# A change to a kernel

A Trainium2 kernel in Tile. Each change is traced through the code before it is run; then its result is given, and at the end why.

## The inputs

From the reference program:

~~~python
kernel_name = 'mk_conv_seq_d1_conv_nhwc128_f3ea0d'
~~~

The reference program's inputs, by name, type and shape:

~~~text
x: float32 [2, 256, 128, 128]
L0_conv_ln_t_w: float32 [128]
L0_conv_ln_t_b: float32 [128]
L0_conv_t_wi: float32 [384, 128]
L0_conv_t_bi: float32 [384]
L0_conv_t_wo: float32 [128, 128]
L0_conv_t_bo: float32 [128]
L0_conv_ln_f_w: float32 [128]
L0_conv_ln_f_b: float32 [128]
L0_conv_f_wi: float32 [384, 128]
L0_conv_f_bi: float32 [384]
L0_conv_f_wo: float32 [128, 128]
L0_conv_f_bo: float32 [128]
L0_conv_ln_n_w: float32 [128]
L0_conv_ln_n_b: float32 [128]
L0_conv_w1: float32 [512, 128]
L0_conv_b1: float32 [512]
L0_conv_w2: float32 [128, 512]
L0_conv_b2: float32 [128]
~~~

## The kernel

This version passes the check below. Parts that the changes do not touch are left out, as marked.

~~~python
import math
from contextlib import ExitStack
from functools import partial
import concourse.bass as bass
import concourse.tile as tile
from concourse import mybir
from concourse.masks import make_identity
from concourse._compat import with_exitstack
F32 = mybir.dt.float32
BF16 = mybir.dt.bfloat16
I32 = mybir.dt.int32
AF = mybir.ActivationFunctionType
# ... lines 13 to 15 left out
DRAM = bass.MemoryType.DRAM
P = 128
H = 4
D = 32
BAND = 16
EPS = 1e-5
NEG = -1e38
NT = 4
GA = 8
GB = 16
RUN = 32
TURNED = 4
SAFE = 30.0
LIMIT = 60.0
BANK = 512
HALF = P // 2
LARGE = 1e20
EXP_SET = "natural_log_exp_and_others"
class Consts:
    pass
def load_constants(ctx, tc, x, t_wiT, t_woT, f_wiT, f_woT, w1T, w2T, cols, rows):
    nc = tc.nc
    B, T, FB, C = x.shape
    k = Consts()
    k.NI = w1T.shape[1] // P
# ... lines 41 to 67 stand in the diff
    k.ones = const.tile([P, P], F32, name="ones")
    nc.vector.memset(k.ones, 1.0)
    k.ident = const.tile([P, P], F32, name="ident")
    make_identity(nc, k.ident)
    k.mhalf = const.tile([P, NT], F32, name="mhalf")
    nc.vector.memset(k.mhalf, -0.5)
    dram = ctx.enter_context(tc.tile_pool(name="dram", bufs=1, space=DRAM))
    k.x1 = [dram.tile([T, FB, C], F32, name=f"x1_{b}") for b in range(B)]
    return k
def shifted_path(tc, k, x, out):
    nc = tc.nc
    B, T, FB, C = x.shape
    NI = k.NI
    NC_T = T // P
    scale = 1.0 / math.sqrt(D)
    with ExitStack() as ctx:
        gconst = ctx.enter_context(tc.tile_pool(name="gconst", bufs=1))
        xpool = ctx.enter_context(tc.tile_pool(name="gx", bufs=3))
        work = ctx.enter_context(tc.tile_pool(name="gwork", bufs=3))
        small = ctx.enter_context(tc.tile_pool(name="gsmall", bufs=6))
        ps_s = ctx.enter_context(tc.tile_pool(name="gps_s", bufs=2, space=PSUM))
        ps = ctx.enter_context(tc.tile_pool(name="gps", bufs=4, space=PSUM))
        ident_b = gconst.tile([P, P], BF16, name="ident_b")
        nc.vector.tensor_copy(ident_b, k.ident)
# ... lines 92 to 106 left out
        for i in (2, 7):
            t = gconst.tile([P, 1], F32, name=f"bqs{i}")
            nc.vector.tensor_scalar_mul(t, k.cols[:, i : i + 1], scale)
            bqs.append(t)
        def col(i):
            return k.cols[:, i : i + 1]
        def norm_transposed(src, w_col, b_col):
# ... lines 114 to 119 left out
            nc.gpsimd.tensor_scalar(rstd, mv[:, :, 1], EPS, None, ALU.add)
# ... lines 121 to 123 left out
            for i in range(NT):
                nc.vector.tensor_scalar(
                    xh[:, i, :], src(i), mv[:, i, 0:1], rstd[:, i : i + 1], ALU.subtract, ALU.mult
                )
                nc.tensor.transpose(xp[:, i * P : (i + 1) * P], xh[:, i, :], k.ident)
            xnT = work.tile([P, NT * P], F32, name="xnT")
            nc.scalar.activation(xnT, xp, AF.Identity, bias=col(b_col), scale=col(w_col))
            return xnT
        def attention(src, dst, which, banks, mask, exp_after):
            c0 = 5 * which
            xnT = norm_transposed(src, c0, c0 + 1)
            wi, wo = k.wiT[which], k.woT[which]
            qp = ps.tile([P, NT * P], F32, name="qp", tag="ps")
            nc.tensor.matmul(qp, wi[:, 0:C], xnT, start=True, stop=True)
            qT = work.tile([P, NT * P], F32, name="qT")
            nc.scalar.activation(qT, qp, AF.Identity, bias=bqs[which], scale=scale)
            kp = ps.tile([P, NT * P], F32, name="kp", tag="ps")
            nc.tensor.matmul(kp, wi[:, C : 2 * C], xnT, start=True, stop=True)
            kT = work.tile([P, NT * P], F32, name="kT")
            nc.scalar.activation(kT, kp, AF.Identity, bias=col(c0 + 3), scale=1.0)
            vp = ps.tile([P, NT, C], F32, name="vp", tag="ps")
            for i in range(NT):
                nc.tensor.matmul(
                    vp[:, i], xnT[:, i * P : (i + 1) * P], wi[:, 2 * C : 3 * C], start=True, stop=True
# ... lines 148 to 222 left out
            for bi, (_, cols_) in enumerate(banks):
                for c, (ki, n, m, qi) in enumerate(cols_):
                    first = c == 0 or qi >= cols_[c - 1][3] + cols_[c - 1][2]
                    last = c == len(cols_) - 1 or cols_[c + 1][3] >= qi + m
# ... lines 227 to 272 left out
        for b in range(B):
            x1v = k.x1[b].rearrange("t f c -> f t c")
            outv = out[b].rearrange("t f c -> f t c")
            for t0 in range(0, T, GB):
# ... lines 277 to 288 left out
                for g in range(0, GB, NT):
                    cur = x2[:, g : g + NT, :]
                    xnT = norm_transposed(lambda i: cur[:, i, :], 10, 11)
                    hT = work.tile([P, NI, NT * P], F32, name="hT", bufs=2)
# ... lines 293 to 298 left out
                    res = work.tile([P, NT, C], F32, name="res")
# ... lines 300 to 302 left out
                    zp = ps.tile([P, NT, C], F32, name="zp", tag="ps")
# ... lines 304 to 311 left out
def by_rows(t):
    return t.rearrange("p (t i q) -> p i t q", i=NT, q=D)
def by_tile(t):
    return t.rearrange("p (i t q) -> p i t q", i=NT, q=D)
class Group:
    four = None
    def __init__(self, path, src, dst, before=None, store=None):
        self.path, self.src, self.dst = path, src, dst
        self.before, self.store = before, store
    def load(self):
        if self.before is not None:
            self.before()
    def bias(self):
        pass
    def statistics(self):
        path, vector = self.path, self.path.vector
        self.mv = self.means()
        stats = path.small.tile([P, NT, 6], F32, name="stats")
        for i in range(NT):
            vector.bn_stats(stats[:, i, :], self.src()[:, i, :])
        for i in range(NT):
            vector.bn_aggr(self.mv[:, i, :], stats[:, i, :])
    def means(self):
        if self.four is None:
            return self.path.small.tile([P, NT, 2], F32, name="mv", bufs=16)
        if self is self.four.groups[0]:
            self.four.mv = self.path.small.tile([P, NT * NT, 2], F32, name="mvs", bufs=3)
        return self.four.part(self.four.mv, self)
    def root(self):
        path, gpsimd = self.path, self.path.gpsimd
        self.rstd = path.small.tile([P, NT], F32, name="rstd", bufs=16)
        gpsimd.tensor_scalar(self.rstd, self.mv[:, :, 1], EPS, None, ALU.add)
        gpsimd.tensor_tensor(self.rstd, self.rstd, path.k.mhalf, ALU.pow)
    def root_by_scalar(self, to=None):
        path, n = self.path, self.mv.shape[1]
        ln = path.small.tile([P, n], F32, name=f"lnv{n}")
        path.scalar.activation(ln, self.mv[:, :, 1], AF.Ln, bias=path.eps)
        self.root0 = path.small.tile([P, n], F32, name="root0") if to is None else to
        path.scalar.activation(self.root0, ln, AF.Exp, scale=-0.5)
    def root_in_bank(self):
        path = self.path
        self.root_by_scalar(path.ps[path.banks["b2"]][:, 0 : self.mv.shape[1]])
    def refine(self):
        path, vector, y, n = self.path, self.path.vector, self.root0, self.mv.shape[1]
        t = path.small.tile([P, n], F32, name=f"vy{n}")
        vector.scalar_tensor_tensor(t, self.mv[:, :, 1], EPS, y, ALU.add, ALU.mult)
        vector.scalar_tensor_tensor(t, t, -0.5, y, ALU.mult, ALU.mult)
        self.rstd = path.small.tile([P, n], F32, name="rstd" if n == NT else "rstds", bufs=16 if n == NT else 3)
        vector.scalar_tensor_tensor(self.rstd, t, 1.5, y, ALU.add, ALU.mult)
    def normalize(self):
        path, vector = self.path, self.path.vector
        row = D + 1
        run = 5 * row
        xh = path.work.tile([P, NT * run], F32, name="xh", bufs=2)
        self.xh = xh.rearrange("p (t c w) -> p c t w", t=NT, w=row)[:, 0:H, :, 0:D]
        for i in range(NT):
            a = i == NT - 1
            to = i * run - a * row
            vector.tensor_scalar(
                xh[:, to : to + run].rearrange("p (c w) -> p c w", w=row)[:, :, 0:D], self.src(i, a * D),
                self.mv[:, i, 0:1], self.rstd[:, i : i + 1], ALU.subtract, ALU.mult,
            )
    def turn(self):
        path = self.path
        z = path.work.tile([P, H, P], F32, name="z", bufs=2)
        path.vector.transpose(
            z.rearrange("p c (t q) -> p c t q", q=D), self.xh
        )
        self.turned = path.dram.tile([H, D, NT, P], F32, name="turned")
        for i in range(NT):
            path.sync.dma_start(self.turned[:, :, i, :].rearrange("c a x -> a c x"), z[rows_of(i)])
    def fetch(self):
        path = self.path
        self.xnT = path.work.tile([P, NT * P], F32, name="xnT")
        path.sync.dma_start(self.xnT, self.turned.rearrange("c a i x -> (c a) (i x)"))
    def normalize_flat(self):
        path = self.path
        self.xh = path.work.tile([P, NT, P], F32, name="xh", bufs=2)
        for i in range(NT):
# ... lines 391 to 397 stand in the diff
            path.tensor.matmul(
# ... lines 399 to 405 stand in the diff
        pass
    def first_mask(self):
        pass
    def second_half(self):
        pass
    def second_function(self):
        pass
    def second_mask(self):
        pass
    def queries_keys(self):
        pass
    def take_query(self):
        pass
    def take_key(self):
        pass
    def values(self):
        pass
    def take_values(self):
        pass
# ... lines 425 to 434 left out
class Four(Group):
    def __init__(self, path, groups):
        self.path, self.groups = path, groups
        for group in groups:
            group.four = self
    def part(self, tile, group):
        i = self.groups.index(group) * NT
        return tile[:, i : i + NT]
    def refine(self):
        super().refine()
        for group in self.groups:
            group.rstd = self.part(self.rstd, group)
class Attention(Group):
    which = None
    swapped = ()
    place = {}
    def bias(self):
        self.path.gpsimd.tensor_tensor(
            self.dst(), self.src(), self.path.k.orow[self.which].unsqueeze(1).to_broadcast([P, NT, P]), ALU.add
        )
    def queries_keys(self):
        path = self.path
        wf = path.k.wf[self.which]
        self.qp = path.bank([P, NT * P], "qp", self.place.get("qp", path.held.pop("qp", None)))
        product(path, self.qp, wf[:, 0:P], self.xnT)
        self.kp = path.bank([P, NT * P], "kp", self.place.get("kp"))
        product(path, self.kp, wf[:, P : 2 * P], self.xnT)
    def take_query(self):
        path = self.path
        self.qT = path.work.tile([P, NT * P], F32, name="qT")
        path.scalar.activation(self.qT, self.qp, AF.Identity, bias=path.k.bq[self.which], scale=1.0)
    def take_key(self):
        path = self.path
        self.kT = path.work.tile([P, NT * P], F32, name="kT")
        path.scalar.copy(self.kT, self.kp)
    def values(self):
        path = self.path
        wv = path.k.wf[self.which][:, 2 * P : 3 * P]
        self.vp = path.bank([P, NT, P], "vp", self.place.get("vp"))
        for i in range(NT):
            product(path, self.vp[:, i], self.xnT[:, i * P : (i + 1) * P], wv, turn=2 if i in self.swapped else 0)
    def take_values(self):
        path = self.path
        self.v = path.work.tile([P, NT, P], F32, name="v", bufs=4)
        path.scalar.copy(self.v, self.vp)
    def invert(self):
        path = self.path
# ... lines 482 to 484 left out
        path.scalar.activation(self.r0, ln, AF.Exp, scale=-1.0)
# ... lines 486 to 490 left out
        path, vector = self.path, self.path.vector
# ... lines 492 to 503 left out
        path = self.path
# ... lines 505 to 511 left out
def rows_of(h):
    return slice(h * D, (h + 1) * D)
def product(path, out, weights, x, start=True, stop=True, turn=0):
    for c in range(P // D):
        path.tensor.matmul(out[rows_of(c)], weights[:, rows_of((c + turn) % NT)], x, start=start, stop=stop)
class OverTime(Attention):
    which = 0
    swapped = (1, 3)
    early, late = (1, 2), (0, 3)
    def values(self):
        path = self.path
        wv = path.k.wf[self.which][:, 2 * P : 3 * P]
        self.vp = [path.bank([P, 2, P], "vp", self.place.get(f"vp{s}")) for s in range(2)]
        for i in range(NT):
            product(
                path, self.vp[i // 2][:, i % 2], self.xnT[:, i * P : (i + 1) * P], wv, turn=2 if i in self.swapped else 0
            )
    def take_values(self):
        path = self.path
        self.v = path.work.tile([P, NT, P], F32, name="v", bufs=4)
        for s in range(2):
            path.scalar.copy(self.v[:, 2 * s : 2 * s + 2], self.vp[s])
    def first_tiles(self):
        path = self.path
# ... lines 536 to 538 left out
        path = self.path
# ... lines 540 to 553 left out
    def first_weights(self, heads):
        for h in heads:
            self.path.scalar.activation(self.p0[:, :, h], self.s0[h], AF.Exp)
# ... lines 557 to 560 left out
        path = self.path
# ... lines 562 to 565 left out
    def mask_first(self):
        self.mask(self.p0[:, :, :, 0:P])
# ... lines 568 to 570 left out
    def add(self, s):
        self.path.gpsimd.tensor_tensor(self.p1[:, s, :, 1], self.p1[:, s, :, 0], self.p0[:, s, :, P : 2 * P], ALU.add)
    def weigh(self):
        path, v = self.path, self.v
        rp = path.bank([P, 2, 2, P], "rp", self.place.get("rp"))
        for n in range(2):
            for h in range(H):
                w = self.p1[:, :, h, 1] if n else self.p0[:, :, h, 0:P]
                path.tensor.matmul(rp[rows_of(h), :, n], path.k.ones[:, 0:D], w, start=True, stop=True)
        op = path.bank([P, 2, 2 * P], "op", self.place.get("op"))
        for s in range(2):
            for h in range(H):
                r = rows_of(h)
                path.tensor.matmul(op[r, s, :], v[:, 2 * s, r], self.p0[:, s, h], start=True, stop=False)
            for h in range(H):
                r = rows_of(h)
# ... lines 587 to 595 left out
def time_scores(old, new):
    if new is not None:
        new.first_tiles()
    if old is not None:
        old.second_tiles()
    for kind, h, s, e in TIME_ORDER:
        if kind == "s" and old is not None:
            old.second_scores(int(h), int(s), int(e) * HALF)
        if kind == "f" and new is not None:
            new.first_scores(int(h), int(s), int(e) * HALF)
class OverBands(Attention):
# ... lines 607 to 609 left out
    def scores(self, heads):
        path = self.path
        self.sp = {h: path.bank([P, NT * P], "sp") for h in heads}
        for i in range(NT):
            for e in range(2):
                keys = slice(e * HALF, (e + 1) * HALF)
                a = i * P + e * (HALF - BAND)
                q = slice(a, a + HALF + BAND)
                for h in heads:
                    r = rows_of(h)
# ... lines 620 to 623 left out
    def first_function(self):
        path = self.path
        for h in range(H - self.by_vector, H):
            sp = self.sp[h].rearrange("p (i q) -> p i q", i=NT)
            path.vector.scalar_tensor_tensor(
                sp, sp, LIMIT, path.band.unsqueeze(1).to_broadcast([P, NT, P]), ALU.min, ALU.add
# ... lines 630 to 633 left out
        path = self.path
# ... lines 635 to 644 left out
    def weigh(self):
        path = self.path
        path.held = {name: path.turn_of_bank() for name in self.follow}
        self.rp = path.bank([P, NT * P], "rp")
        for h in range(H):
            path.tensor.matmul(
                self.rp[rows_of(h), :], path.k.ones[:, 0:D], self.p[:, h].rearrange("p i q -> p (i q)"),
                start=True, stop=True,
            )
        self.op = path.bank([P, NT * P], "op")
        for i in range(NT):
            c = slice(i * P, (i + 1) * P)
            for h in range(H):
# ... lines 658 to 663 stand in the diff
            self.dst(), self.src(), path.k.rows[:, 2:3, :].to_broadcast([P, NT, P]), ALU.add
        )
    def hidden(self, js):
        path = self.path
        for j in js:
            self.hp[j] = path.bank([P, NT * P], "hp")
            product(path, self.hp[j], path.k.w1f[:, j * P : (j + 1) * P], self.xnT)
    def gelus(self, js):
        path = self.path
        for j in js:
            path.scalar.activation(
                by_rows(self.hT[:, j, :]), by_tile(self.hp[j]), AF.Gelu,
                bias=path.k.b1[:, j : j + 1], scale=1.0,
            )
    def first_half(self):
        self.hp = {}
        self.hT = self.path.work.tile([P, self.path.k.NI, NT * P], F32, name="hT", tag="h", bufs=2)
        self.hidden((0, 1))
    def first_function(self):
        self.gelus((0, 1))
    def second_half(self):
        self.hidden((2, 3))
    def second_function(self):
# ... lines 687 to 701 stand in the diff
        self.tc, self.engine = tc, engine
    def __getattr__(self, name):
        emit = getattr(self.engine, name)
        def pinned(*args, **kwargs):
            return self.tc.keep_in_program_order(emit(*args, **kwargs))
        return pinned
class BoundedPath:
    def __init__(self, ctx, tc, k):
        self.tc, self.nc, self.k = tc, tc.nc, k
        self.xpool = ctx.enter_context(tc.tile_pool(name="xpool", bufs=3))
        self.work = ctx.enter_context(tc.tile_pool(name="work", bufs=3))
        self.small = ctx.enter_context(tc.tile_pool(name="small", bufs=6))
        ps = ctx.enter_context(tc.tile_pool(name="ps", bufs=1, space=PSUM))
        self.ps = [ps.tile([P, BANK], F32, name=f"bank{i}", tag=f"bank{i}") for i in range(8)]
        self.next_bank = 0
        self.inputs = 0
        self.held = {}
        self.banks = dict(zip(("a1", "a2", "b0", "b3", "a0", "a3", "b1", "b2"), range(8)))
# ... lines 720 to 726 stand in the diff
        self.tests = once.tile([P, 6], F32, name="tests")
        self.eps = once.tile([P, 1], F32, name="eps")
        tc.nc.vector.memset(self.eps, EPS)
        self.band = once.tile([P, P], F32, name="band")
        tc.nc.gpsimd.memset(self.band, 0.0)
        for s in (1, -1):
            tc.nc.gpsimd.affine_select(
                out=self.band, in_=self.band, compare_op=ALU.is_ge, fill=-1e30, base=BAND,
                pattern=[[-s, P]], channel_multiplier=s,
# ... lines 736 to 739 left out
    def bank(self, shape, name, i=None):
        flat = self.ps[self.turn_of_bank() if i is None else i][:, 0 : math.prod(shape[1:])]
        if len(shape) == 2:
            return flat
        names = "abc"[: len(shape) - 1]
        sizes = dict(zip(names, shape[1:]))
        return flat.rearrange(f"p ({' '.join(names)}) -> p {' '.join(names)}", **sizes)
    @staticmethod
    def of_times(ap, i, f):
        o = ap.shape[0] // P
        return ap.rearrange("(o t q) f c -> o q t f c", o=o, q=D)[i % o][:, :, f]
    @staticmethod
    def of_bands(ap, a, n):
        return ap[a : a + n].rearrange("t (m q) c -> q (t m) c", q=D)
    def quad(self, held, name, bufs):
        held[name] = self.xpool.tile([P, NT, NT, P], F32, name=name, tag=name, bufs=bufs)
    def input_quad(self, held):
        self.inputs += 1
        if self.inputs % 5 == 0:
            held["x"] = self.k.x0
        else:
            self.quad(held, "x", 4)
    @staticmethod
    def longer(quad, i, a):
        return quad.rearrange("p s t c -> p (s t c)")[:, i * P - a : (i + 1) * P + D - a]
    def groups(self, x, out):
        nc, k = self.nc, self.k
        B, T, FB, C = x.shape
        NC_T = T // P
        for b in range(B):
            for f0 in range(0, FB, GA):
                held = {}
                def load(g, f0=f0, b=b, held=held):
                    if b == f0 == 0:
                        held["x"] = k.x0
                        return
                    if g == 0:
                        self.input_quad(held)
                    f = f0 + g // NC_T * NT
                    self.sync.dma_start(held["x"][rows_of(g)], self.of_times(x[b], g, slice(f, f + NT)))
                def store(g, f0=f0, b=b, held=held):
                    for i in range(NT if g % 2 else 0):
                        f = f0 + i // NC_T * NT + g
                        self.sync.dma_start(
                            self.of_times(k.x1[b], i, slice(f - 1, f + 1)), held["res"][rows_of(i), :, g - 1 : g + 1]
                        )
                def part(name, g, i=None, a=0, held=held):
                    if name == "res" and name not in held:
                        self.quad(held, "res", 2)
                    if i is not None:
                        return self.longer(held[name], i * NT + g, a)
                    return held[name][:, :, g]
                for g in range(NT):
                    yield OverTime(self, partial(part, "x", g), partial(part, "res", g), partial(load, g), partial(store, g))
        for b in range(B):
            for r0 in range(0, T, RUN):
                run = []
                for t0 in range(r0, r0 + RUN, GB):
                    held = {}
                    def load(g, t0=t0, b=b, held=held):
                        if g == 0:
                            self.input_quad(held)
                            self.quad(held, "x2", 2 * RUN // GB)
                        self.sync.dma_start(
                            held["x"][rows_of(g)].rearrange("q g t c -> q (g t) c"),
# ... lines 805 to 814 stand in the diff
                            self.quad(held, "res", 2)
                        if i is not None:
                            return self.longer(held[name], g * NT + i, a)
                        return held[name][:, g]
                    run += [(g, part, load, store) for g in range(NT)]
                for g, part, load, _ in run:
                    yield OverBands(self, partial(part, "x", g), partial(part, "x2", g), partial(load, g))
                for g, part, _, store in run:
# ... lines 823 to 831 stand in the diff
        wf = self.once.tile([P, 3 * C], F32, name=f"wf{a}")
        col = k.cols[:, 5 * a : 5 * a + 1]
        engine.tensor_scalar(wf[:, 0:C], k.wiT[a][:, 0:C], col, 1.0 / math.sqrt(D), ALU.mult, ALU.mult)
# ... lines 835 to 873 stand in the diff
        vector.tensor_tensor(gk, gq, gk, ALU.mult)
        for h in range(H):
            r = rows_of(h)
            vector.tensor_reduce(self.tests[r, 3 * a : 3 * a + 1], gk[r, r], AX.X, ALU.add)
        for j, w in ((1, k.wf[a][:, 2 * C : 3 * C]), (2, k.woT[a])):
            self.scalar.activation(gq, w, AF.Square, accum_out=self.tests[:, 3 * a + j : 3 * a + j + 1])
    def verdict(self):
        vector, C = self.vector, P
        tp = self.bank([P, 6], "tp")
        self.tensor.matmul(tp, self.k.ones, self.tests, start=True, stop=True)
        ok = self.once.tile([P, 6], F32, name="ok")
        for a in range(2):
            vector.tensor_scalar(
                ok[:, 3 * a : 3 * a + 1], tp[:, 3 * a : 3 * a + 1], SAFE * SAFE / (C * (C + 1)), None, ALU.is_le
            )
            vector.tensor_scalar(
                ok[:, 3 * a + 1 : 3 * a + 3], tp[:, 3 * a + 1 : 3 * a + 3], LARGE, None, ALU.is_le
            )
        allok = self.once.tile([P, 1], F32, name="allok")
# ... lines 893 to 928 stand in the diff
            if 0 <= n < len(groups):
                for name in names:
                    getattr(groups[n], name)()
        def at(n, kind):
            return 0 <= n < len(groups) and isinstance(groups[n], kind)
        def do_at(n, kind, *names):
            if at(n, kind):
                do(n, *names)
        for i in range(len(groups) - 2):
            if at(i, OverBands) and at(i + 2, OverBands):
                groups[i].follow = ("yp", "qp")
        run0 = [i for i in range(len(groups)) if at(i, OverBands)][: RUN // NT]
# ... lines 941 to 953 stand in the diff
            old, new = (groups[i] if at(i, OverTime) else None for i in (n, n + 1))
            if bands[2] and feeds[1]:
# ... lines 956 to 972 stand in the diff
            if new is not None:
                new.first_weights(new.early[:1])
            if old is not None:
                old.second_weights(old.early)
                old.mask_second()
                old.add(0)
# ... lines 979 to 1019 stand in the diff
                new.first_weights(new.late)
            if bands[2] or turn:
                do(n - 2, "output", "finish")
            if n == len(groups):
                self.bounded = self.nc.values_load(self.flag[0:1, 0:1], min_val=0, max_val=1)
            do(n - 1, "divide")
            if bands[2] or turn:
                do_at(n + 5, FeedForward, "statistics")
            if not turn:
                do(n, "second_half", "second_function")
            if n in run0:
                do(n, "bias")
            if not bands[2] and old is None:
                do_at(n, FeedForward, "bias")
                do_at(n + A, OverBands, "bias")
                if at(n - 1, FeedForward) and at(n - 2, OverBands):
                    do_at(n + A - 1, OverBands, "statistics", "root")
                if not turn:
# ... lines 1038 to 1050 stand in the diff
            if n == ff[2]:
                self.verdict()
            do_at(n, OverTime, "bias")
            if new is not None:
                new.mask_first()
# ... lines 1056 to 1071 stand in the diff
        path.run(x, out)
        return path.bounded
@with_exitstack
def conv_seq_kernel(
    ctx: ExitStack,
    tc: tile.TileContext,
    x: bass.AP,
    t_wiT: bass.AP,
    t_woT: bass.AP,
# ... lines 1081 to 1083 left out
    w2T: bass.AP,
    cols: bass.AP,
    rows: bass.AP,
    out: bass.AP,
):
    k = load_constants(ctx, tc, x, t_wiT, t_woT, f_wiT, f_woT, w1T, w2T, cols, rows)
# ... lines 1090 to 1092 left out
def kernel(**inputs):
# ... lines 1094 to 1097 left out
    C = a["x"].shape[-1]
# ... lines 1099 to 1101 left out
    columns += [a["ln_n_w"], a["ln_n_b"], *a["b1"].reshape(-1, C)]
    arrays = {
        "x": a["x"],
        "t_wiT": a["t_wi"].T,
        "t_woT": a["t_wo"].T,
        "f_wiT": a["f_wi"].T,
        "f_woT": a["f_wo"].T,
        "w1T": a["w1"].T,
        "w2T": a["w2"].T,
        "cols": np.stack(columns, axis=1),
        "rows": np.stack([a["t_bo"], a["f_bo"], a["b2"]]),
# ... lines 1113 to 1115 left out
    args = [
        nc.dram_tensor(k, v.shape, mybir.dt.from_np(v.dtype), kind="ExternalInput").ap()
        for k, v in arrays.items()
    ]
    args.append(nc.dram_tensor("out", a["x"].shape, F32, kind="ExternalOutput").ap())
# ... lines 1121 to 1124 left out
~~~

## The check

Each version is built for the chip and then run in the instruction-level simulator with its race detector on. The run must end, and the outputs must be finite and agree with the reference within bounds. A version can fail by a data race, a semaphore race, a deadlock, NaN or inf, wrong values, a read of memory that it has not written, or a refusal by the build. The simulator fills memory that was never written with NaN and refuses most reads of bytes that still belong to an earlier tile. Tile gives a tile its slot at its first write; tiles of one tag take their slots in the order in which the code first writes them, while other ready work may be reordered; a deadlock over slots is found when the kernel is built.

## Change 1, to the kernel above

~~~diff
--- before.py
+++ after.py
@@ -41,27 +41,27 @@
     const = ctx.enter_context(tc.tile_pool(name="const", bufs=1))
     k.const = const
     sync, scalar = InOrder(tc, nc.sync), InOrder(tc, nc.scalar)
-    k.cols = const.tile([P, 16], F32, name="cols_sb")
-    scalar.dma_start(k.cols, cols)
     k.x0 = const.tile([P, NT, NT, C], F32, name="x0")
-    def tokens(g, n):
+    def tokens(g, n, queues):
         for i in range(NT):
             f = i // (T // P) * NT + g
-            sync.dma_start(k.x0[rows_of(i), :, g : g + n], BoundedPath.of_times(x[0], i, slice(f, f + n)))
+            queues[i % 2].dma_start(k.x0[rows_of(i), :, g : g + n], BoundedPath.of_times(x[0], i, slice(f, f + n)))
     def weight(src, n, name):
         t = const.tile([P, n], F32, name=name)
         scalar.dma_start(t, src)
         return t
-    tokens(0, 1)
+    tokens(0, 1, (sync, scalar))
+    k.cols = const.tile([P, 16], F32, name="cols_sb")
+    sync.dma_start(k.cols, cols)
     t_wi = weight(t_wiT, 3 * C, "t_wiT_sb")
     scalar.preload_act_table_set(EXP_SET)
-    tokens(1, 1)
+    tokens(1, 1, (sync, sync))
     k.wiT = (t_wi, weight(f_wiT, 3 * C, "f_wiT_sb"))
     k.woT = (weight(t_woT, C, "t_woT_sb"), weight(f_woT, C, "f_woT_sb"))
     k.rows = const.tile([P, 3, C], F32, name="rows_sb")
     for i in range(3):
         sync.dma_start(k.rows[:, i, :], rows[i : i + 1, :].partition_broadcast(P).squeeze(1))
-    tokens(2, 2)
+    tokens(2, 2, (sync, sync))
     k.w1T = weight(w1T, k.NI * P, "w1T_sb")
     k.w2T = const.tile([P, k.NI, C], F32, name="w2T_sb")
     scalar.dma_start(k.w2T, w2T.rearrange("(j p) c -> p j c", p=P))
@@ -391,7 +391,7 @@
             path.vector.tensor_scalar(
                 self.xh[:, i], self.src()[:, i], self.mv[:, i, 0:1], self.rstd[:, i : i + 1], ALU.subtract, ALU.mult
             )
-    def turn_by_tensor(self, bank):
+    def turn_by_tensor(self, bank, engine):
         path = self.path
         self.turned = path.bank([P, NT, NT, D], "turn", bank)
         for i in range(NT):
@@ -399,7 +399,8 @@
                 self.turned[:, i].rearrange("p i q -> p (i q)"), self.xh[:, i], path.k.ident, start=True, stop=True
             )
         self.xnT = path.work.tile([P, NT * P], F32, name="xnT")
-        path.scalar.copy(self.xnT.rearrange("p (i t q) -> p t i q", i=NT, q=D), self.turned)
+        to = self.xnT.rearrange("p (i t q) -> p t i q", i=NT, q=D)
+        (engine.copy if engine is path.scalar else engine.tensor_copy)(to, self.turned)
     def first_half(self):
         pass
     def first_function(self):
@@ -658,6 +659,7 @@
                 r = rows_of(h)
                 path.tensor.matmul(self.op[r, c], self.v[:, i, r], self.p[:, h, i, :], start=True, stop=True)
 class FeedForward(Group):
+    last = False
     def bias(self):
         path = self.path
         path.gpsimd.tensor_tensor(
@@ -687,15 +689,25 @@
         self.gelus((2, 3))
     def weigh(self):
         path, NI = self.path, self.path.k.NI
-        self.zp = path.bank([P, NT, P], "zp")
+        if self.last:
+            zp = [path.bank([P, P], "zp") for i in range(NT)]
+        else:
+            self.zp = path.bank([P, NT, P], "zp")
+            zp = [self.zp[:, i] for i in range(NT)]
+        self.zps = zp
         for i in range(NT):
             for j in range(NI):
                 product(
-                    path, self.zp[:, i], self.hT[:, j, i * P : (i + 1) * P], path.k.w2T[:, j, :],
+                    path, zp[i], self.hT[:, j, i * P : (i + 1) * P], path.k.w2T[:, j, :],
                     start=(j == 0), stop=(j == NI - 1),
                 )
     def divide(self):
-        self.path.vector.tensor_tensor(self.dst(), self.zp, self.dst(), ALU.add)
+        if self.last:
+            for i in range(NT):
+                dst = self.dst()[:, i]
+                self.path.vector.tensor_tensor(dst, self.zps[i], dst, ALU.add)
+        else:
+            self.path.vector.tensor_tensor(self.dst(), self.zp, self.dst(), ALU.add)
         self.store()
 class InOrder:
     def __init__(self, tc, engine):
@@ -720,7 +732,7 @@
         self.tensor, self.vector = InOrder(tc, tc.nc.tensor), InOrder(tc, tc.nc.vector)
         self.scalar, self.gpsimd = InOrder(tc, tc.nc.scalar), InOrder(tc, tc.nc.gpsimd)
         self.sync = InOrder(tc, tc.nc.sync)
-        k.wf, k.bq = [], []
+        k.wf, k.bq, k.wn, k.orow, self.op = [], [], [], [], []
         self.dram = ctx.enter_context(tc.tile_pool(name="turns", bufs=3, space=DRAM))
         self.zero = 0.0
         self.once = once = ctx.enter_context(tc.tile_pool(name="once", bufs=1))
@@ -805,10 +817,13 @@
                             self.of_bands(k.x1[b], t0 + NT * g, NT),
                         )
                     def store(g, t0=t0, b=b, held=held):
-                        for i in range(NT if g % 2 else 0):
-                            self.sync.dma_start(
-                                self.of_bands(out[b], t0 + NT * i + g - 1, 2),
-                                held["res"][rows_of(i), g - 1 : g + 1].rearrange("q g t c -> q (g t) c"),
+                        last = b == B - 1 and t0 == T - GB
+                        n = 1 if last and g > 1 else 2
+                        for i in range(NT if (g + 1) % n == 0 else 0):
+                            queue = self.scalar if last and g == NT - 1 and i % 2 else self.sync
+                            queue.dma_start(
+                                self.of_bands(out[b], t0 + NT * i + g + 1 - n, n),
+                                held["res"][rows_of(i), g + 1 - n : g + 1].rearrange("q g t c -> q (g t) c"),
                             )
                     def part(name, g, i=None, a=0, held=held):
                         if name == "res" and name not in held:
@@ -823,9 +838,10 @@
                     yield FeedForward(self, partial(part, "x2", g), partial(part, "res", g), None, partial(store, g))
     def warm(self, banks):
         for i in banks:
-            bank = self.bank([P, 3, P], "warm", i)
+            n = 3 if i in (0, 1, 4, 5) else 2
+            bank = self.bank([P, n, P], "warm", i)
             self.tensor.matmul(
-                bank, self.k.ones, self.k.ident.unsqueeze(1).to_broadcast([P, 3, P]), start=True, stop=True
+                bank, self.k.ones, self.k.ident.unsqueeze(1).to_broadcast([P, n, P]), start=True, stop=True
             )
     def fold(self, a, engine):
         k, C = self.k, P
@@ -835,39 +851,64 @@
         engine.tensor_scalar(wf[:, C : 3 * C], k.wiT[a][:, C : 3 * C], col, None, ALU.mult)
         k.wf.append(wf)
     def fold_products(self):
-        k = self.k
-        self.bp = self.bank([P, 2], "bp", 0)
-        for a in range(2):
-            self.tensor.matmul(
-                self.bp[:, a : a + 1], k.wiT[a][:, 0:P], k.cols[:, 5 * a + 1 : 5 * a + 2], start=True, stop=True
-            )
+        k, C = self.k, P
+        self.bp = self.bank([P, 2, 2], "bp", 0)
+        for j in range(2):
+            for a in range(2):
+                self.tensor.matmul(
+                    self.bp[:, j, a : a + 1], k.wiT[a][:, 2 * j * C : (2 * j + 1) * C], k.cols[:, 5 * a + 1 : 5 * a + 2],
+                    start=True, stop=True,
+                )
     def fold_biases(self):
         k = self.k
         for a in range(2):
             bq = self.once.tile([P, 1], F32, name=f"bq{a}")
             self.vector.tensor_scalar(
-                bq, self.bp[:, a : a + 1], k.cols[:, 5 * a + 2 : 5 * a + 3], 1.0 / math.sqrt(D), ALU.add, ALU.mult
+                bq, self.bp[:, 0, a : a + 1], k.cols[:, 5 * a + 2 : 5 * a + 3], 1.0 / math.sqrt(D), ALU.add, ALU.mult
             )
             k.bq.append(bq)
-    def squares(self):
-        k, tensor, scalar, C = self.k, self.tensor, self.scalar, P
-        brp = self.bank([P, 2, P], "brp", 5)
-        gk = self.bank([P, 2, P], "gk", 4)
-        gq = [self.bank([P, P], "gq", 6 + a) for a in range(2)]
-        br = self.once.tile([1, 2, P], F32, name="br")
+    def fold_values(self):
+        self.bv = self.once.tile([P, 2], F32, name="bv")
+        for a in range(2):
+            c = 5 * a + 4
+            self.scalar.activation(
+                self.bv[:, a : a + 1], self.bp[:, 1, a : a + 1], AF.Identity, bias=self.k.cols[:, c : c + 1]
+            )
+    def fold_output(self, a, bank):
+        k = self.k
+        orow, wn = (self.once.tile([P, P], F32, name=f"{name}{a}") for name in ("orow", "wn"))
+        self.scalar.activation(orow, k.ones, AF.Copy, scale=self.bv[:, a : a + 1])
+        op = self.bank([P, P], "op", bank)
+        self.tensor.matmul(op, orow, k.woT[a], start=True, stop=True)
+        self.gpsimd.tensor_scalar(wn, k.woT[a], -1.0, None, ALU.mult)
+        k.orow.append(orow)
+        k.wn.append(wn)
+        self.op.append(op)
+    def fold_row(self, a):
+        self.vector.tensor_tensor(self.k.orow[a], self.op[a], self.k.rows[:, a, :], ALU.add)
+    def square_keys(self, bank):
+        k, C = self.k, P
+        gk = self.bank([P, 2, P], "gk", bank)
         self.gs = self.once.tile([P, 2, 2, P], F32, name="gs")
         for a in range(2):
-            tensor.matmul(brp[0:1, a], k.bq[a], k.ident, start=True, stop=True)
-        scalar.copy(br, brp[0:1])
+            wk = k.wf[a][:, C : 2 * C]
+            self.tensor.matmul(gk[:, a], wk, wk, start=True, stop=True)
+        self.scalar.copy(self.gs[:, 0], gk)
+    def bias_rows(self, bank):
+        k = self.k
+        brp = self.bank([P, 2, P], "brp", bank)
+        self.br = self.once.tile([1, 2, P], F32, name="br")
         for a in range(2):
-            wf = k.wf[a]
-            tensor.matmul(gk[:, a], wf[:, C : 2 * C], wf[:, C : 2 * C], start=True, stop=True)
-        scalar.copy(self.gs[:, 0], gk)
+            self.tensor.matmul(brp[0:1, a], k.bq[a], k.ident, start=True, stop=True)
+        self.scalar.copy(self.br, brp[0:1])
+    def square_queries(self, bank):
+        k, C = self.k, P
+        gq = self.bank([P, 2, P], "gq", bank)
         for a in range(2):
-            wf = k.wf[a]
-            tensor.matmul(gq[a], wf[:, 0:C], wf[:, 0:C], start=True, stop=False)
-            tensor.matmul(gq[a], br[:, a], br[:, a], start=False, stop=True)
-            scalar.copy(self.gs[:, 1, a], gq[a])
+            wq = k.wf[a][:, 0:C]
+            self.tensor.matmul(gq[:, a], wq, wq, start=True, stop=False)
+            self.tensor.matmul(gq[:, a], self.br[:, a], self.br[:, a], start=False, stop=True)
+        self.vector.tensor_copy(self.gs[:, 1], gq)
     def test(self, a):
         k, vector, C = self.k, self.vector, P
         gk, gq = self.gs[:, 0, a], self.gs[:, 1, a]
@@ -893,36 +934,85 @@
         vector.tensor_reduce(allok, ok, AX.X, ALU.min)
         self.flag = self.k.const.tile([P, 1], I32, name="flag")
         vector.tensor_copy(self.flag, allok)
-    def fold_outputs(self):
-        k, tensor, scalar, C = self.k, self.tensor, self.scalar, P
-        bp = self.bank([P, 2], "bp", 1)
-        self.orowp = self.bank([P, 2, P], "op", 5)
-        bv = self.once.tile([P, 2], F32, name="bv")
-        k.orow = [self.once.tile([P, C], F32, name=f"orow{a}") for a in range(2)]
-        k.wn = [self.once.tile([P, C], F32, name=f"wn{a}") for a in range(2)]
-        for a in range(2):
-            c0 = 5 * a
-            tensor.matmul(bp[:, a : a + 1], k.wiT[a][:, 2 * C :], k.cols[:, c0 + 1 : c0 + 2], start=True, stop=True)
-        for a in range(2):
-            c0 = 5 * a
-            scalar.activation(bv[:, a : a + 1], bp[:, a : a + 1], AF.Identity, bias=k.cols[:, c0 + 4 : c0 + 5])
-            scalar.activation(k.orow[a], k.ones, AF.Copy, scale=bv[:, a : a + 1])
-            tensor.matmul(self.orowp[:, a], k.orow[a], k.woT[a], start=True, stop=True)
-            self.gpsimd.tensor_scalar(k.wn[a], k.woT[a], -1.0, None, ALU.mult)
-    def fold_rows(self):
-        for a in range(2):
-            self.vector.tensor_tensor(self.k.orow[a], self.orowp[:, a], self.k.rows[:, a, :], ALU.add)
     def fold_hidden(self):
         k = self.k
-        b1p = self.bank([P, k.NI], "b1p", 3)
+        b1p = self.bank([P, k.NI], "b1p")
         for j in range(k.NI):
             self.tensor.matmul(
                 b1p[:, j : j + 1], k.w1T[:, j * P : (j + 1) * P], k.cols[:, 11:12], start=True, stop=True
             )
         k.b1 = self.once.tile([P, k.NI], F32, name="b1")
         self.vector.tensor_tensor(k.b1, b1p, k.cols[:, 12 : 12 + k.NI], ALU.add)
+    def fold_first(self):
+        k = self.k
         k.w1f = self.once.tile([P, k.NI * P], F32, name="w1f")
         self.gpsimd.tensor_scalar(k.w1f, k.w1T, k.cols[:, 10:11], None, ALU.mult)
+    def start(self, groups):
+        first, second, third, fourth, fifth = groups[:5]
+        b = self.banks
+        for group in groups[:NT]:
+            group.load()
+        self.warm(range(8))
+        self.fold_products()
+        first.statistics()
+        self.fold(0, self.vector)
+        self.fold(1, self.gpsimd)
+        first.root_by_scalar()
+        self.fold_values()
+        self.square_keys(5)
+        first.refine()
+        first.normalize_flat()
+        self.fold_biases()
+        first.turn_by_tensor(4, self.scalar)
+        second.statistics()
+        second.root_by_scalar()
+        self.fold_output(0, 0)
+        self.bias_rows(1)
+        second.refine()
+        second.normalize_flat()
+        self.fold_row(0)
+        third.statistics()
+        for i in range(NT, 3 * NT - 2):
+            groups[i].load()
+        Attention.place = dict(qp=2, kp=3, vp0=6, vp1=7)
+        first.queries_keys()
+        first.take_query()
+        first.take_key()
+        first.values()
+        first.take_values()
+        self.fold_output(1, 0)
+        self.fold_first()
+        second.turn_by_tensor(2, self.vector)
+        third.root_by_scalar()
+        third.refine()
+        third.normalize_flat()
+        self.fold_row(1)
+        fourth.statistics()
+        time_scores(None, first)
+        Attention.place = dict(qp=b["a2"], kp=b["b1"], vp0=b["b0"], vp1=b["b2"])
+        first.first_weights(first.early)
+        for i in range(3 * NT - 2, 3 * NT):
+            groups[i].load()
+        first.first_weights(first.late)
+        self.square_queries(b["b3"])
+        second.queries_keys()
+        second.take_query()
+        second.take_key()
+        first.mask_first()
+        second.values()
+        second.take_values()
+        third.turn_by_tensor(b["a1"], self.vector)
+        fifth.statistics()
+        fourth.root_by_scalar()
+        fourth.refine()
+        fourth.normalize_flat()
+        fifth.root_by_scalar()
+        self.hand_banks_on()
+    def hand_banks_on(self):
+        b = self.banks
+        self.banks = dict(
+            a1=b["b3"], a2=b["a2"], b0=b["a0"], b3=b["a3"], a0=b["a1"], a3=b["b1"], b1=b["b0"], b2=b["b2"]
+        )
     def run(self, x, out):
         groups = list(self.groups(x, out))
         def do(n, *names):
@@ -941,13 +1031,10 @@
         times = range(3 * NT, run0[-1] + 1)
         fours = {i + NT - 1: Four(self, groups[i : i + NT]) for i in times[::NT]}
         A = RUN // NT
+        groups[-1].last = True
         ff = [i for i in range(len(groups)) if at(i, FeedForward)][2:]
-        self.warm(range(3))
-        self.fold(0, self.vector)
-        self.fold(1, self.gpsimd)
-        self.fold_products()
-        self.warm(range(3, 8))
-        for n in range(-12, len(groups) + 2):
+        self.start(groups)
+        for n in range(len(groups) + 2):
             feeds = [at(n - 2 + i, FeedForward) for i in range(5)]
             bands = [at(n - 2 + i, OverBands) for i in range(5)]
             turn = feeds[2] and bands[1]
@@ -956,17 +1043,18 @@
                 self.scalar.preload_act_table_set(EXP_SET)
             do_at(n + 4, FeedForward, "root")
             do(n, "first_half", "first_function", "first_mask")
-            if n >= 0:
-                if n + 5 < 3 * NT:
-                    do(n + 5, "statistics")
-                if n + 2 * NT in times:
-                    do(n + 2 * NT, "statistics")
+            if n == 0:
+                do(4, "refine")
+            if n + 5 < 3 * NT:
+                do(n + 5, "statistics")
+            if n + 2 * NT in times:
+                do(n + 2 * NT, "statistics")
             if old is not None or new is not None:
                 time_scores(old, new)
                 b = self.banks
                 Attention.place = dict(yp=b["b0"], rp=b["b3"], op=b["a1"], qp=b["a2"], kp=b["b1"], vp0=b["b0"], vp1=b["b2"])
             else:
-                Attention.place = dict(qp=2, kp=3, vp0=6, vp1=7) if n == -2 else {}
+                Attention.place = {}
             if old is not None:
                 old.second_weights(old.late)
                 do(n - 2, "output")
@@ -979,41 +1067,27 @@
                 old.add(1)
             if new is not None:
                 new.first_weights(new.early[1:])
-            if n >= 0:
-                if n + 5 < 3 * NT:
-                    do(n + 5, "root_in_bank")
-                if n + 2 * NT in fours:
-                    fours[n + 2 * NT].root_in_bank()
+            if n + 5 < 3 * NT:
+                do(n + 5, "root_in_bank")
+            if n + 2 * NT in fours:
+                fours[n + 2 * NT].root_in_bank()
             if turn:
                 do(n, "second_half", "second_function")
             if n + 3 >= TURNED:
                 do_at(n + 3, OverTime, "fetch")
             do_at(n + 2, (OverBands, FeedForward), "fetch")
             for i in (2 * n + 12, 2 * n + 13) if n < 2 else (n + 14,):
-                if i >= NT:
-                    do(i, "load")
-            if n < -8:
-                do(n + 12, "load")
+                do(i, "load")
             do_at(n + 3, (OverBands, FeedForward), "normalize", "turn")
-            if n + 4 < TURNED:
-                do(n + 4, "normalize_flat")
-            else:
-                do_at(n + 4, OverTime, "normalize", "turn")
-            if n == -4:
-                groups[0].turn_by_tensor(4)
+            do_at(n + 4, OverTime, "normalize", "turn")
             if old is not None:
                 do(n - 2, "finish")
-            if n >= 0:
-                if n + 5 < 3 * NT:
-                    do(n + 5, "refine")
-                if n + 2 * NT in fours:
-                    fours[n + 2 * NT].refine()
-            if n < 0:
-                do(n + 5, "statistics")
+            if n + 5 < 3 * NT:
+                do(n + 5, "refine")
+            if n + 2 * NT in fours:
+                fours[n + 2 * NT].refine()
             if not bands[2] and not turn:
                 do_at(n + 5, FeedForward, "statistics")
-            if n == -5:
-                self.fold_biases()
             do(n - 1, "weigh")
             do(n - 1, "invert_exactly" if turn else "invert")
             if new is not None:
@@ -1038,13 +1112,8 @@
                     do_at(n + A, OverBands, "statistics", "root")
             do_at(n + 2, OverTime, "queries_keys", "take_query", "take_key")
             do_at(n + 1, OverBands, "queries_keys", "take_query", "take_key")
-            if n < 0:
-                do_at(n + 5, OverTime, "root_by_scalar", "refine")
-            if n == -5:
-                self.squares()
-                self.fold_outputs()
-            if n == -4:
-                self.fold_rows()
+            if n == run0[2]:
+                self.fold_hidden()
             for i in range(2):
                 if n == ff[i]:
                     self.test(i)
@@ -1056,16 +1125,11 @@
             if not bands[2] and not turn and old is None:
                 do(n - 2, "output", "finish")
             do_at(n + 2, OverTime, "values", "take_values")
-            if 0 < n + 3 < TURNED:
-                groups[n + 3].turn_by_tensor(2 if n == -2 else self.banks["a1"])
-            if n == -2:
-                self.fold_hidden()
+            if n + 3 < TURNED:
+                groups[n + 3].turn_by_tensor(self.banks["a1"], self.vector)
             do_at(n + 1, OverBands, "values", "take_values")
             if old is not None or new is not None:
-                b = self.banks
-                self.banks = dict(
-                    a1=b["b3"], a2=b["a2"], b0=b["a0"], b3=b["a3"], a0=b["a1"], a3=b["b1"], b1=b["b0"], b2=b["b2"]
-                )
+                self.hand_banks_on()
 def bounded_path(tc, k, x, out):
     with ExitStack() as ctx:
         path = BoundedPath(ctx, tc, k)
~~~

### Trace

1. Hunks in order.
   - Constants: index 0 of `k.x0` is filled before `k.cols`. `tokens` takes `queues`, and `cols` moves to sync.
   - `turn_by_tensor` gains `engine`.
   - `FeedForward.last`: four `zp` banks and four additions.
   - Lists `k.wn`, `k.orow` and `self.op` appear.
   - The last `store` has `n` of 1 or 2, with some DMAs on scalar.
   - `warm` writes 384 columns in banks 0, 1, 4, 5 and 256 in 2, 3, 6, 7.
   - `fold_products` makes `bp` [P,2,2]. The folds and squares are split up.
   - `fold_hidden` takes a rotating bank at `n == run0[2]`, and `w1f` moves to `fold_first`.
   - `start` replaces trips -12 to -1, and `hand_banks_on` is the old rotation.

2. Constants. Is `k.cols` or `x0` read before it is written? With g=0, `queues[i % 2]` sends i=0,2 to sync and i=1,3 to scalar, each to its own 32 partitions. Later calls with g=1 (n=1) and g=2 (n=2) complete index 0..3. `cols` is loaded before every fold. Tile derives waits from tile accesses, so changing queue loses nothing.

3. Bank 0 in `start`. `fold_products` writes four columns: `2 * j * C` gives 0:C and 2C:3C, the query and value weights. `fold_values` reads `bp[:, 1, a]` with cols 4 and 9; `fold_biases` reads `bp[:, 0, a]`. Both are emitted before `fold_output(0, 0)` overwrites the bank. `fold_row(0)` reads `op[0]` before `fold_output(1, 0)`, and `fold_row(1)` reads before `time_scores(None, first)`. Every reuse follows its readers, and Tile orders same-bank pairs within a tensor.

4. Names. `first.take_query` needs `k.bq[0]`, and `fold_biases` precedes it. `bias_rows(1)` needs both `bq`, also present. `square_keys` needs both `wf`, appended by the two folds in order 0, 1. `k.orow[a]` and `k.wn[a]` are appended in order 0, 1; `k.orow[a]` is first needed by `fold_row(a)`, which follows its `fold_output`, and `k.wn[a]` by output in the loop. `path.op` is a list on the path, while `weigh` sets `self.op` on a group, so they do not clash.

5. Does sharing a bank in `square_queries` spoil accumulation? For a=0 a start matmul is followed by the closing one; only then does a=1 start. The Trainium skill's PSUM page says first_mm clears a whole bank's bits but not its data. The a=0 sum is complete, so lost bits do no harm. The vector copy of [P,2,P] to fp32 SBUF is legal. `br` lives on one partition and is written in `bias_rows` beforehand.

6. Banks for the first groups. Initially a1=0, a2=1, b0=2, b3=3, a0=4, a3=5, b1=6, b2=7. First uses qp=2, kp=3, vp=6,7. `second.turn_by_tensor(2, ...)` follows `take_query`. Then `square_queries` uses 3 after `take_key`; second uses qp=1, kp=6, vp=2,7; third turns in bank 0 after all first weights. The rotation then gives a1=3, a2=1, b0=4, b3=5, a0=0, a3=6, b1=2, b2=7, as the old trip -1 left it. The loop calls `turn_by_tensor` for group 3 only, at n=0, since `n + 3 < TURNED`.

7. Could the narrower `warm` expose unwritten PSUM? The score tiles are in left-out lines, but their consumers show shapes: `p0[:, s, h]` spans 2P columns for two s, so a first tile is 512 wide; `p1[:, s, :, 0]` suggests 256 per head in the second tile. If half-key products skip earlier queries, the first-tile gaps would be columns 0:64 and 256:320. The 384 columns of banks 0, 1, 4, 5 cover that. At n=0 the first-role banks are 3, 1, 0, 6: 3 and 6 have received a full 512-column `kp`, 1 a full `qp`, 0 a full turn. Second-role banks are 4, 5, 2, 7. Banks 4 and 2 had full turns, 5 is a first-score bank with 384 warmed columns, and 7 has 256 from `warm` and `vp1`. Bank 7 stays b2 in every rotation and is never a first tile.

8. What of bank 7 in band scores? Those skip 48 of each 128 columns in each key half, including i=3, at columns 464:512 for the lower keys. The former 384-column warming did not cover those either, so something else must have filled the bank before a band score read it. The rotation before `run0[2]` is unchanged, because every removed prologue allocation named its bank. The exact scores lines are partly left out; no printed line gives a new hole.

9. `fold_hidden` shifts the rotation once, between keys and values of group n+1. Is any unread bank overwritten? At that point `rp` and `op` of n-1 have been consumed by invert and divide, the scores by their functions, qp and kp by `take_query` and `take_key`. The held qp was popped, and yp went to the output earlier in the step. b1p is read immediately into `k.b1`. The first gelu runs after all eight groups of `run0`, so `k.b1` and `k.w1f` exist.

10. Statistics and loads. `start` loads 0..3, 4..9, then 10, 11; loop trips 0 and 1 load 12..15 and trip 2 loads 16. Group 4 reads all partitions of its quad and needs loads 4..7, emitted before `fifth.statistics()`. Its `root0` comes from `fifth.root_by_scalar()`, `do(4, "refine")` runs at n=0, and normalize comes later in the trip. Statistics 5 starts at n=0. None is missing or doubled.

11. Slots. `xh` has two: second is turned before third normalizes, third before fourth, and at n=0 fourth and group 4 hold two. `xnT` has three: groups 0, 1, 2 in `start`, and group 3 takes group 0's slot after its values. `root0` has six with at most a few live. No allocation waits for a later-emitted reader.

12. Operands. The vector `tensor_copy` has one PSUM source and an fp32 SBUF target, [P,4,4,32] both sides. `InOrder` forwards the method, and `engine is path.scalar` compares the same object. gpsimd gets only SBUF operands.

13. Last group. Four `zp` banks of 128 columns come when no further hidden products are issued; the earlier hp banks have been read by gelus. `self.zps[i]` and `self.dst()[:, i]` are both [P,P], with one PSUM input. Store: g=0 none; g=1 n=2 writes 0:2; g=2 n=1 writes 2:3; g=3 writes 3:4. Rows `t0+NT*i+g+1-n` match, and nothing is skipped or repeated. Scalar takes i=1,3 of g=3 after the additions.

14. Weighing: no fault found. The riskiest access is the score read in banks now warmed less; `n = 3 if i in (0, 1, 4, 5) else 2`, with full `kp` writes to 3 and 6, closes it as far as the printed lines reach. The forecast is a pass.

Verdict before the run: it passes the check (chance of passing: 87 in 100).

### Result

The version passed the check. It also gave the right result on a Trainium2 chip.

## Why change 1 passed

A near version read memory that it had not written, or went out of bounds:

~~~text
RuntimeError: Attempt to read data for psum tensor bank0_115 (id: 1) accessed memory that's partially uninitialized
~~~

From that version to this one:

~~~diff
--- before.py
+++ after.py
@@ -26,5 +26,4 @@
 RUN = 32
 TURNED = 4
-WARM = 2
 SAFE = 30.0
 LIMIT = 60.0
@@ -840,7 +839,8 @@
     def warm(self, banks):
         for i in banks:
-            bank = self.bank([P, WARM, P], "warm", i)
+            n = 3 if i in (0, 1, 4, 5) else 2
+            bank = self.bank([P, n, P], "warm", i)
             self.tensor.matmul(
-                bank, self.k.ones, self.k.ident.unsqueeze(1).to_broadcast([P, WARM, P]), start=True, stop=True
+                bank, self.k.ones, self.k.ident.unsqueeze(1).to_broadcast([P, n, P]), start=True, stop=True
             )
     def fold(self, a, engine):
~~~

The place most easily broken is the first scores into banks that no full-width product has written. `time_scores(None, first)` runs with a1=0, a2=1, a0=4, a3=5. Before it, bank 4 received the full 512-column turn of `first`. Bank 0 received only `warm`, four columns of `bp` and 128 columns of `op`; bank 1 received `warm` and `brp` on one partition; bank 5 received `warm` and 256 columns of `gk`.

`self.p0[:, :, h]` then takes a whole score bank through `AF.Exp`, masked-out places included. The products go by `HALF`, so they leave parts of a bank to older bytes. The line `n = 3 if i in (0, 1, 4, 5) else 2` fills columns 0 to 383 there.

The near version had `WARM = 2`, 256 columns in every bank. Its message names `bank0_115` as "partially uninitialized". The versions differ only in that width, so the unwritten bytes lie in columns 256 to 383; the likely pair is the missing start of the second 256-column half, read by an `Exp` of `first_weights`. Banks 3 and 6 need no third block, since `kp` fills them first. The rule that every byte such an `Exp` reads must have been written comes from the check and the message.

The trace in hindsight. The forecast was right. Step 7 decided it: it placed the gaps at 0:64 and 256:320 and let the 384 columns of banks 0, 1, 4, 5 cover them. The near run supports the second gap for bank 0 only. Recounted: loads 4 to 9, 10 and 11, then 12 to 16; rotated banks a1=3, a2=1, a0=0, a3=6; stored parts 0:2, 2:3, 3:4. The score spans in step 7 were inferred from shapes, with the scoring lines left out. Step 8 assumed that something else fills bank 7, and step 9 that the rotation lands on a free bank; the passing run settles step 8 for the simulator, for step 9 it shows only that the outputs agree within bounds, and the chip run gave right values.

To carry over. When a change narrows or moves writes that pre-fill PSUM banks, list for each bank the columns written before the first whole-bank read, and compare them with the columns that the partial products skip.
